# A change to a kernel

A Trainium2 kernel in Tile. Each change is traced through the code before it is run; then its result is given, and at the end why.

## The inputs

The reference program's inputs, by name, type and shape:

~~~text
x: float32 [8, 512, 512]
ctx_2048: float32 [8, 64, 512]
mask_BxS2_bk0: bool [8, 64]
L0_ffn_w1: float32 [2048, 512]
L0_ffn_g1: float32 [512]
L0_ffn_w2: float32 [2048, 512]
L0_ffn_g2: float32 [512]
L0_ffn_w3: float32 [512, 2048]
L0_ffn_g3: float32 [2048]
~~~

## The kernel

This version passes the check below. Lines that stand in the diff are not repeated here, as marked.

~~~python
# ... lines 1 to 3 stand in the diff
from concourse import mybir
from concourse._compat import with_exitstack
from concourse.masks import make_identity
# ... lines 7 to 23 stand in the diff
    tc: tile.TileContext,
    x: bass.AP,
    mem: bass.AP,
    mask: bass.AP,
    w1: bass.AP,
    g1: bass.AP,
    w2: bass.AP,
    g2: bass.AP,
    w3: bass.AP,
    g3: bass.AP,
    out: bass.AP,
):
    nc = tc.nc
    B, S, D = x.shape
    M = mem.shape[1]
    H = w1.shape[0]
    NC = S // P
# ... lines 41 to 356 stand in the diff
]
_OUTS = [((8, 512, 512), "float32")]
def kernel(**inputs):
    import numpy as _np
    import concourse.bacc as _bacc
    import concourse.tile as _tile
    from concourse import mybir as _mybir
    from concourse.bass_utils import run_bass_kernel_spmd as _run
    nc = _bacc.Bacc("TRN2", target_bir_lowering=False, num_devices=1)
    arrays, args = {}, []
    for name in _INS:
        a = _np.ascontiguousarray(inputs[name])
        arrays[f"in_{name}_dram"] = a
        args.append(nc.dram_tensor(f"in_{name}_dram", a.shape, _mybir.dt.from_np(a.dtype), kind="ExternalInput").ap())
    for i, (shape, dtype) in enumerate(_OUTS):
        dt = _mybir.dt.from_np(_np.dtype(dtype))
        args.append(nc.dram_tensor(f"out_{i}_dram", shape, dt, kind="ExternalOutput").ap())
    with _tile.TileContext(nc) as tc:
        kernel_body(tc, *args)
    r = _run(nc, [arrays], core_ids=[0])
    return r.results[0]["out_0_dram"]
~~~

## The check

Each version is built for the chip and then run in the instruction-level simulator with its race detector on. The run must end, and the outputs must be finite and agree with the reference within bounds. A version can fail by a data race, a semaphore race, a deadlock, NaN or inf, wrong values, a read of memory that it has not written, or a refusal by the build. The simulator fills memory that was never written with NaN and refuses most reads of bytes that still belong to an earlier tile. Tile gives a tile its slot at its first write; tiles of one tag take their slots in the order in which the code first writes them, while other ready work may be reordered; a deadlock over slots is found when the kernel is built.

## Change 1, to the kernel above

~~~diff
--- before.py
+++ after.py
@@ -1,3 +1,4 @@
+from collections import deque
 from contextlib import ExitStack
 import concourse.bass as bass
 import concourse.tile as tile
@@ -7,17 +8,17 @@
 F32 = mybir.dt.float32
 F16 = mybir.dt.float16
 BF16 = mybir.dt.bfloat16
+I32 = mybir.dt.int32
 U8 = mybir.dt.uint8
 AF = mybir.ActivationFunctionType
 ALU = mybir.AluOpType
 AX = mybir.AxisListType
 P = 128
-OFFSET = 1536.0
-MAGIC = float(2**23 + 0x6600)
 ROUND = float(3 * 2**22)
 LN_EPS = 1e-5
 EPS = 1e-8
 NEG = -1e30
+LN2 = 0.6931471805599453
 @with_exitstack
 def kernel_body(
     ctx: ExitStack,
@@ -41,316 +42,465 @@
     ND = D // P
     NH = H // P
     HC = 512
-    NHC = H // HC
+    HW = 1024
+    NW = H // HW
+    NK = 4
     const = ctx.enter_context(tc.tile_pool(name="const", bufs=1))
     wpool = ctx.enter_context(tc.tile_pool(name="wq", bufs=1))
-    xpool = ctx.enter_context(tc.tile_pool(name="x", bufs=B))
+    big = ctx.enter_context(tc.tile_pool(name="big", bufs=8))
     small = ctx.enter_context(tc.tile_pool(name="small", bufs=4))
-    ps_mm = ctx.enter_context(tc.tile_pool(name="ps_mm", bufs=4, space=bass.MemoryType.PSUM))
-    ps_tr = ctx.enter_context(tc.tile_pool(name="ps_tr", bufs=2, space=bass.MemoryType.PSUM))
-    ps_o = ctx.enter_context(tc.tile_pool(name="ps_o", bufs=2, space=bass.MemoryType.PSUM))
+    fp = ctx.enter_context(tc.tile_pool(name="fp", bufs=2))
+    att = ctx.enter_context(tc.tile_pool(name="att", bufs=2))
+    ps_mm = ctx.enter_context(tc.tile_pool(name="ps_mm", bufs=3, space=bass.MemoryType.PSUM))
+    ps_o = ctx.enter_context(tc.tile_pool(name="ps_o", bufs=1, space=bass.MemoryType.PSUM))
+    ps_a = ctx.enter_context(tc.tile_pool(name="ps_a", bufs=1, space=bass.MemoryType.PSUM))
+    def bcast(ap, shape):
+        return ap.rearrange("p (n o) -> p n o", o=1).broadcast_to(shape)
     ident = const.tile([P, P], F32, name="ident")
     make_identity(nc, ident)
-    ident_h = const.tile([P, P], F16, name="ident_h")
-    nc.vector.tensor_copy(ident_h, ident)
     ident_b = const.tile([P, P], BF16, name="ident_b")
     nc.vector.tensor_copy(ident_b, ident)
     mean_w = const.tile([P, P], F32, name="mean_w")
     nc.vector.memset(mean_w, 1.0 / (H * D))
+    ones = const.tile([2, P], F32, name="ones")
+    nc.vector.memset(ones, 1.0)
     neg_half = const.tile([P, NC], F32, name="neg_half")
     nc.vector.memset(neg_half, -0.5)
-    mask_u8 = const.tile([P, B, M], U8, name="mask_u8")
-    nc.gpsimd.dma_start(
-        mask_u8.rearrange("p b m -> p (b m)"),
-        mask.rearrange("b m -> (b m)").partition_broadcast(P),
-    )
-    keep = const.tile([P, B, M], F32, name="keep")
-    nc.vector.tensor_copy(keep, mask_u8)
+    round_c = const.tile([P, 1], F32, name="round_c")
+    nc.vector.memset(round_c, ROUND)
+    alpha = const.tile([P, 3], F32, name="alpha")
     mask_bias = const.tile([P, B, M], F32, name="mask_bias")
-    nc.vector.tensor_scalar(mask_bias, keep, -NEG, NEG, ALU.mult, ALU.add)
     valid = const.tile([P, B], F32, name="valid")
-    nc.vector.tensor_reduce(valid, keep, AX.X, ALU.max)
+    g_bc = const.tile([P, 2, D], F32, name="g_bc")
+    g3_bc = const.tile([P, H], F32, name="g3_bc")
     w1T = wpool.tile([P, ND, H], BF16, name="w1T")
     w2T = wpool.tile([P, ND, H], BF16, name="w2T")
     w3T = wpool.tile([P, NH, D], BF16, name="w3T")
-    w_mean = const.tile([P, 3], F32, name="w_mean")
-    alpha = const.tile([P, 3], F32, name="alpha")
-    xs = []
+    def masks():
+        mask_u8 = const.tile([P, B, M], U8, name="mask_u8")
+        nc.gpsimd.dma_start(
+            mask_u8.rearrange("p b m -> p (b m)"),
+            mask.rearrange("b m -> (b m)").partition_broadcast(P),
+        )
+        keep = att.tile([P, D], F32, tag="t", name="keep")
+        keep = keep.rearrange("p (b m) -> p b m", m=M)
+        nc.vector.tensor_copy(keep, mask_u8)
+        nc.vector.tensor_scalar(mask_bias, keep, -NEG, NEG, ALU.mult, ALU.add)
+        nc.vector.tensor_reduce(valid, keep, AX.X, ALU.max)
     def rsqrt(dst, src, n):
         nc.gpsimd.tensor_tensor(dst, src, neg_half[:, :n], ALU.pow)
-    with (
-        tc.tile_pool(name="raw", bufs=5) as rawp,
-        tc.tile_pool(name="att", bufs=2) as attp,
-        tc.tile_pool(name="att3", bufs=3) as att3,
-    ):
-        def load_x(b):
-            xt = xpool.tile([P, NC, D], F32, tag="x", name=f"x_{b}")
-            nc.gpsimd.dma_start(xt, x[b].rearrange("(p c) d -> p c d", c=NC))
-            mt = attp.tile([M, D], F32, tag="mem", name=f"mem_{b}", bufs=3)
-            nc.gpsimd.dma_start(mt, mem[b])
-            xs.append(xt)
-            return mt
-        def scores(b, mt):
-            xt = xs[b]
-            mTp = ps_tr.tile([P, ND, M], F32, tag="tr", name=f"mTp_{b}")
+    raw = {}
+    def load_w(i):
+        w = (w1, w2, w3)[i]
+        raw[i] = []
+        for k in range(NK):
+            t = big.tile([P, H], F32, tag="big", name=f"raw_{i}_{k}")
+            if i < 2:
+                rows = w[k * (H // NK) : (k + 1) * (H // NK), :]
+                nc.sync.dma_start(
+                    t.rearrange("p (j d) -> p j d", d=D), rows.rearrange("(j p) d -> p j d", p=P)
+                )
+            else:
+                nc.sync.dma_start(t, w[k * P : (k + 1) * P, :])
+            raw[i].append(t)
+    def quantise_w(i):
+        part = small.tile([P, NK], F32, tag="part", name=f"part_{i}")
+        for k in range(NK):
+            if k % 2:
+                nc.vector.tensor_reduce(
+                    part[:, k : k + 1], raw[i][k], AX.X, ALU.add, apply_absolute_value=True
+                )
+            else:
+                size = fp.tile([P, H], BF16, tag="hT", name=f"size_{i}_{k}", bufs=3)
+                nc.scalar.activation(size, raw[i][k], AF.Abs, accum_out=part[:, k : k + 1])
+            yield
+        tot = small.tile([P, 1], F32, tag="tot", name=f"tot_{i}")
+        nc.vector.tensor_reduce(tot, part, AX.X, ALU.add)
+        pm = ps_a.tile([P, 1], F32, tag="a", name=f"pm_{i}")
+        nc.tensor.matmul(pm, mean_w, tot, start=True, stop=True)
+        s = small.tile([P, 1], F32, tag="w_mean", name=f"w_mean_{i}")
+        nc.vector.tensor_copy(s, pm)
+        inv = small.tile([P, 1], F32, tag="inv", name=f"inv_{i}")
+        nc.vector.tensor_scalar(inv, s, EPS, None, ALU.add)
+        nc.vector.reciprocal(inv, inv)
+        yield
+        for k in range(NK):
+            t = raw[i][k]
+            nc.scalar.activation(t, t, AF.Tanh, scale=inv)
+            q = fp.tile([P, H], BF16, tag="hT", name=f"tq_{i}_{k}", bufs=3)
+            nc.vector.tensor_scalar(q, t, ROUND, -ROUND, ALU.add, ALU.add)
+            if i < 2:
+                pt = ps_mm.tile([P, ND, NK, P], BF16, tag="mm", name=f"pw_{i}_{k}")
+                for d in range(ND):
+                    for j in range(NK):
+                        at = j * D + d * P
+                        nc.tensor.transpose(pt[:, d, j, :], q[:, at : at + P], ident_b)
+                wT = (w1T, w2T)[i]
+                nc.vector.tensor_copy(
+                    wT[:, :, k * HC : (k + 1) * HC], pt.rearrange("p d j h -> p d (j h)")
+                )
+            else:
+                nc.sync.dma_start_transpose(w3T[:, :, k * P : (k + 1) * P], q)
+            if k == 0:
+                arctanh(i, s)
+            yield
+    def arctanh(i, s):
+        def t1(name, dt=F32):
+            return small.tile([P, 1], dt, tag="at_" + name, name=f"at_{name}_{i}", bufs=2)
+        den, y = t1("den"), t1("y")
+        nc.vector.tensor_scalar(den, s, -1.0, 1.0, ALU.mult, ALU.add)
+        rd = t1("rd")
+        nc.vector.reciprocal(rd, den)
+        nc.vector.scalar_tensor_tensor(y, s, 1.0, rd, ALU.add, ALU.mult)
+        ki, mi = t1("ki", I32), t1("mi", I32)
+        nc.vector.tensor_scalar(ki, y.bitcast(I32), 23, None, ALU.logical_shift_right)
+        nc.vector.tensor_scalar(
+            mi, y.bitcast(I32), 0x7FFFFF, 0x3F800000, ALU.bitwise_and, ALU.bitwise_or
+        )
+        kf = t1("kf")
+        nc.vector.tensor_copy(kf, ki)
+        nc.vector.tensor_scalar(kf, kf, -127.0, 0.5 * LN2, ALU.add, ALU.mult)
+        m = mi.bitcast(F32)
+        mp = t1("mp")
+        nc.vector.tensor_scalar(mp, m, 1.0, None, ALU.add)
+        nc.vector.reciprocal(mp, mp)
+        u = t1("u")
+        nc.vector.scalar_tensor_tensor(u, m, -1.0, mp, ALU.add, ALU.mult)
+        low, high = t1("low"), t1("high")
+        nc.vector.tensor_scalar(low, s, 0.25, None, ALU.is_lt)
+        nc.vector.tensor_scalar(high, s, 0.25, None, ALU.is_ge)
+        nc.vector.tensor_tensor(kf, kf, high, ALU.mult)
+        nc.vector.tensor_tensor(u, u, high, ALU.mult)
+        nc.vector.scalar_tensor_tensor(u, s, low, u, ALU.mult, ALU.add)
+        u2, ser = t1("u2"), t1("ser")
+        nc.vector.tensor_tensor(u2, u, u, ALU.mult)
+        nc.vector.tensor_scalar(ser, u2, 1.0 / 15, None, ALU.mult)
+        for n in (13, 11, 9, 7, 5, 3):
+            nc.vector.scalar_tensor_tensor(ser, ser, 1.0 / n, u2, ALU.add, ALU.mult)
+        nc.vector.scalar_tensor_tensor(ser, ser, 1.0, u, ALU.add, ALU.mult)
+        nc.vector.tensor_tensor(ser, ser, kf, ALU.add)
+        rt = t1("rt")
+        rsqrt(rt, den, 1)
+        nc.vector.scalar_tensor_tensor(ser, rt, 0.0, ser, ALU.mult, ALU.add)
+        nc.vector.tensor_scalar(alpha[:, i : i + 1], ser, 1.0 / 127, None, ALU.mult)
+    xs, mts = {}, {}
+    att_state = {}
+    def load_x(b):
+        mt = att.tile([P, D], F32, tag="mem", name=f"mem_{b}")
+        for half in range(2):
+            nc.sync.dma_start(mt[half * M : (half + 1) * M, :], mem[b])
+        mts[b] = mt
+        xt = big.tile([P, NC, D], F32, tag="big", name=f"x_{b}")
+        nc.sync.dma_start(xt, x[b].rearrange("(p c) d -> p c d", c=NC))
+        xs[b] = xt
+    def pre(b):
+        mt, xt = mts[b], xs[b]
+        amax = small.tile([P, 1], F32, tag="amax", name=f"amax_{b}")
+        nc.vector.tensor_reduce(amax, mt, AX.X, ALU.max, apply_absolute_value=True)
+        pr = ps_a.tile([1, P], F32, tag="a", name=f"pam_{b}")
+        nc.tensor.transpose(pr, amax, ident)
+        top = small.tile([1, 1], F32, tag="top", name=f"top_{b}")
+        nc.vector.tensor_reduce(top, pr, AX.X, ALU.max)
+        nc.vector.tensor_scalar(top, top, 2e-38, None, ALU.max)
+        nc.vector.tensor_scalar(
+            top.bitcast(I32), top.bitcast(I32), 0x7F800000, None, ALU.bitwise_and
+        )
+        pe = ps_a.tile([P, 1], F32, tag="a", name=f"pe_{b}")
+        nc.tensor.matmul(pe, ones[0:1, :], top, start=True, stop=True)
+        inv = small.tile([P, 1], F32, tag="minv", name=f"minv_{b}")
+        nc.vector.reciprocal(inv, pe)
+        scale = small.tile([P, 1], F32, tag="mscale", name=f"mscale_{b}")
+        nc.vector.tensor_scalar(scale, pe, float(D) ** -0.5, None, ALU.mult)
+        ve = small.tile([P, 1], F32, tag="ve", name=f"ve_{b}")
+        nc.vector.tensor_scalar(ve, pe, valid[:, b : b + 1], None, ALU.mult)
+        ms = att.tile([P, 2, D], F16, tag="ms", name=f"ms_{b}")
+        nc.scalar.activation(ms[:, 0, :], mt, AF.Copy, scale=inv)
+        nc.vector.scalar_tensor_tensor(ms[:, 1, :], mt, inv, ms[:, 0, :], ALU.mult, ALU.subtract)
+        mT = att.tile([P, 2 * ND, M], F16, tag="mT", name=f"mT_{b}")
+        nc.sync.dma_start_transpose(mT, ms[0:M, :, :].rearrange("p s d -> p (s d)"))
+        mT = mT.rearrange("p (s d) m -> p d s m", s=2)
+        yield
+        mv = small.tile([P, NC, 2], F32, tag="mv", name=f"mv_{b}")
+        for c in range(NC):
+            st = small.tile([P, 6], F32, tag="st", name=f"st_{b}_{c}")
+            nc.vector.bn_stats(st, xt[:, c, :])
+            nc.vector.bn_aggr(mv[:, c, :], st)
+            if c % 2:
+                yield
+        var = small.tile([P, NC], F32, tag="var", name=f"var_{b}")
+        nc.vector.tensor_scalar(var, mv[:, :, 1], LN_EPS, None, ALU.add)
+        rstd = small.tile([P, NC], F32, tag="rstd", name=f"rstd_{b}")
+        rsqrt(rstd, var, NC)
+        shift = small.tile([P, NC], F32, tag="shift", name=f"shift_{b}")
+        nc.vector.scalar_tensor_tensor(shift, mv[:, :, 0], -1.0, rstd, ALU.mult, ALU.mult)
+        psc = ps_a.tile([P, NC, 2, M], F32, tag="a", name=f"psc_{b}")
+        for c in range(NC):
+            t = att.tile([P, D], F32, tag="t", name=f"t_{b}_{c}")
+            nc.scalar.activation(
+                t, xt[:, c, :], AF.Identity, bias=shift[:, c : c + 1], scale=rstd[:, c : c + 1]
+            )
+            xh = att.tile([P, 2, D], F16, tag="xh", name=f"xh_{b}_{c}")
+            nc.scalar.copy(xh[:, 0, :], t)
+            nc.gpsimd.tensor_tensor(xh[:, 1, :], t, xh[:, 0, :], ALU.subtract)
+            xT = att.tile([P, 2 * ND, P], F16, tag="xT", name=f"xT_{b}_{c}")
+            nc.sync.dma_start_transpose(xT, xh.rearrange("p s d -> p (s d)"))
+            for n in range(2 * ND):
+                nc.tensor.matmul(
+                    psc[:, c, :, :].rearrange("p s m -> p (s m)"),
+                    xT[:, n, :],
+                    mT[:, n % ND, :, :],
+                    start=(n == 0),
+                    stop=(n == 2 * ND - 1),
+                )
+            yield
+        sc = att.tile([P, NC, M], F32, tag="sc", name=f"sc_{b}")
+        bias_b = mask_bias[:, b : b + 1, :].broadcast_to([P, NC, M])
+        nc.vector.scalar_tensor_tensor(sc, psc[:, :, 0, :], scale, bias_b, ALU.mult, ALU.add)
+        nc.vector.scalar_tensor_tensor(sc, psc[:, :, 1, :], scale, sc, ALU.mult, ALU.add)
+        mx = small.tile([P, NC], F32, tag="mx", name=f"mx_{b}")
+        nc.vector.tensor_reduce(mx, sc, AX.X, ALU.max)
+        nc.vector.tensor_tensor(sc, sc, bcast(mx, [P, NC, M]), ALU.subtract)
+        att_state[b] = (ms, sc, ve)
+        yield
+    def expo(b):
+        ms, sc, ve = att_state[b]
+        pr = att.tile([P, NC, M], F32, tag="pr", name=f"pr_{b}")
+        nc.scalar.activation(pr, sc, AF.Exp)
+        att_state[b] = (ms, pr, ve)
+    x_sum = {}
+    def post(b):
+        ms, pr, ve = att_state.pop(b)
+        xt = xs[b]
+        rs = small.tile([P, NC], F32, tag="rs", name=f"rs_{b}")
+        nc.vector.tensor_reduce(rs, pr, AX.X, ALU.add)
+        nc.vector.reciprocal(rs, rs)
+        nc.vector.tensor_scalar(rs, rs, ve, None, ALU.mult)
+        ph = att.tile([P, NC, 2, M], F16, tag="ph", name=f"ph_{b}")
+        nc.scalar.copy(ph[:, :, 0, :], pr)
+        nc.vector.tensor_tensor(ph[:, :, 1, :], pr, ph[:, :, 0, :], ALU.subtract)
+        pT = att.tile([P, NC, P], F16, tag="pT", name=f"pT_{b}")
+        nc.sync.dma_start_transpose(pT, ph.rearrange("p c s m -> p (c s m)"))
+        xsum = small.tile([P, NC], F32, tag="xsum", name=f"xsum_{b}")
+        yield
+        for c in range(NC):
+            po = ps_a.tile([P, D], F32, tag="a", name=f"pr_{b}_{c}")
+            for s in range(2):
+                nc.tensor.matmul(po, pT[:, c, :], ms[:, s, :], start=(s == 0), stop=(s == 1))
+            nc.vector.scalar_tensor_tensor(
+                xt[:, c, :], po, rs[:, c : c + 1], xt[:, c, :], ALU.mult, ALU.add,
+                accum_out=xsum[:, c : c + 1],
+            )
+            yield
+        x_sum[b] = xsum
+    ready = {}
+    def quantise_x(b):
+        xt, xsum = xs[b], x_sum.pop(b)
+        nmean = small.tile([P, NC], F32, tag="nmean", name=f"nmean_{b}")
+        nc.vector.tensor_scalar(nmean, xsum, -1.0 / D, None, ALU.mult)
+        for half in range(2):
+            u = f"{b}_{half}"
+            ss = small.tile([P, 2], F32, tag="xss", name=f"xss_{u}")
+            am = small.tile([P, 2, 2], F32, tag="am", name=f"am_{u}")
+            zs = []
+            for i in range(2):
+                c = 2 * half + i
+                xm = fp.tile([P, 1, D], F32, tag="xm", name=f"xm_{b}_{c}")
+                nc.scalar.activation(
+                    xm[:, 0, :], xt[:, c, :], AF.Identity, bias=nmean[:, c : c + 1]
+                )
+                sq = fp.tile([P, HW], BF16, tag="sq", name=f"xsq_{b}_{c}", bufs=1)
+                nc.scalar.activation(
+                    sq[:, :D], xm[:, 0, :], AF.Square, accum_out=ss[:, i : i + 1]
+                )
+                z = fp.tile([P, 2, D], F32, tag="z", name=f"z_{b}_{c}")
+                nc.gpsimd.tensor_tensor(z, xm.broadcast_to([P, 2, D]), g_bc, ALU.mult)
+                nc.vector.tensor_reduce(
+                    am[:, i, :], z, AX.X, ALU.max, apply_absolute_value=True
+                )
+                zs.append(z)
+                yield
+            rr = small.tile([P, 2], F32, tag="rr", name=f"rr_{u}")
+            nc.vector.tensor_scalar(rr, ss, EPS / D, LN_EPS * EPS, ALU.mult, ALU.add)
+            nc.vector.scalar_tensor_tensor(rr, ss, 1.0 / D, rr, ALU.mult, ALU.add)
+            rsqrt(rr, rr, 2)
+            rb = bcast(rr, [P, 2, 2])
+            nc.vector.tensor_tensor(am, am, rb, ALU.mult)
+            nc.vector.tensor_scalar(am, am, 1e-4, None, ALU.max)
+            qs = small.tile([P, 2, 2], F32, tag="qs", name=f"qs_{u}")
+            nc.vector.reciprocal(qs, am)
+            nc.vector.scalar_tensor_tensor(qs, qs, 127.0, rb, ALU.mult, ALU.mult)
+            fac = small.tile([P, 2, 2], F32, tag="fac", name=f"fac_{u}", bufs=5)
+            nc.vector.tensor_tensor(
+                fac, am,
+                alpha[:, 0:2].rearrange("p (o n) -> p o n", o=1).broadcast_to([P, 2, 2]),
+                ALU.mult,
+            )
+            yield
+            for i in range(2):
+                c = 2 * half + i
+                z = zs[i]
+                for g in range(2):
+                    nc.scalar.activation(
+                        z[:, g, :], z[:, g, :], AF.Identity, bias=round_c, scale=qs[:, i, g : g + 1]
+                    )
+                zq = z.rearrange("p g d -> p (g d)").bitcast(BF16)[:, : 2 * D]
+                nc.gpsimd.tensor_scalar(
+                    zq, z.rearrange("p g d -> p (g d)"), 1.0, -ROUND, ALU.mult, ALU.add
+                )
+                zT = fp.tile([P, 2 * ND, P], BF16, tag="zT", name=f"zT_{b}_{c}", bufs=5)
+                nc.sync.dma_start_transpose(zT, zq)
+                ready[b, c] = (zT, fac[:, i, :])
+                yield
+    pending = deque()
+    def down_quarter(state, q):
+        b, c, hT, hfac, po = state
+        for n in range(q * NH // 4, (q + 1) * NH // 4):
+            nc.tensor.matmul(po, hT[:, n, :], w3T[:, n, :], start=(n == 0), stop=(n == NH - 1))
+    def down_end(state):
+        b, c, hT, hfac, po = state
+        xt = xs[b][:, c, :]
+        nc.vector.scalar_tensor_tensor(xt, po, hfac, xt, ALU.mult, ALU.add)
+        if b == B - 1:
+            nc.sync.dma_start(out[b].rearrange("(p c) d -> p c d", c=NC)[:, c, :], xt)
+        elif c == NC - 1:
+            nc.sync.dma_start(out[b].rearrange("(p c) d -> p c d", c=NC), xs[b])
+    def up(b, c, between):
+        zT, fac = ready.pop((b, c))
+        u = f"{b}_{c}"
+        h = big.tile([P, H], F32, tag="big", name=f"h_{u}")
+        ss = small.tile([P, NW], F32, tag="ss", name=f"ss_{u}")
+        am = small.tile([P, NW], F32, tag="ham", name=f"ham_{u}")
+        def linear(g, j):
+            ps = ps_mm.tile([P, HW], F32, tag="mm", name=f"p{g}_{u}_{j}")
+            wT = (w1T, w2T)[g]
             for d in range(ND):
-                nc.tensor.transpose(mTp[:, d, :], mt[:, d * P : (d + 1) * P], ident[:M, :M])
-            mT = attp.tile([P, ND, M], F32, tag="mT", name=f"mT_{b}")
-            nc.scalar.copy(mT, mTp)
-            mv = small.tile([P, NC, 2], F32, tag="mv", name=f"mv_{b}")
-            for c in range(NC):
-                st = small.tile([P, 6], F32, tag="st", name=f"st_{b}_{c}")
-                nc.vector.bn_stats(st, xt[:, c, :])
-                nc.vector.bn_aggr(mv[:, c, :], st)
-            var = small.tile([P, NC], F32, tag="var", name=f"var_{b}")
-            nc.vector.tensor_scalar(var, mv[:, :, 1], LN_EPS, None, ALU.add)
-            rstd = small.tile([P, NC], F32, tag="rstd", name=f"rstd_{b}")
-            rsqrt(rstd, var, NC)
-            psc = ps_mm.tile([P, NC, M], F32, tag="mm", name=f"psc_{b}")
-            for c in range(NC):
-                xl = att3.tile([P, D], F32, tag="xl", name=f"xl_{b}_{c}")
-                nc.vector.tensor_scalar(
-                    xl, xt[:, c, :], mv[:, c, 0:1], rstd[:, c : c + 1], ALU.subtract, ALU.mult
-                )
-                xTp = ps_tr.tile([P, ND, P], F32, tag="tr", name=f"xTp_{b}_{c}")
-                for d in range(ND):
-                    nc.tensor.transpose(xTp[:, d, :], xl[:, d * P : (d + 1) * P], ident)
-                xT = att3.tile([P, ND, P], F32, tag="xT", name=f"xT_{b}_{c}")
-                nc.scalar.copy(xT, xTp)
-                for d in range(ND):
+                for k in range(HW // HC):
+                    at = j * HW + k * HC
                     nc.tensor.matmul(
-                        psc[:, c, :], xT[:, d, :], mT[:, d, :], start=(d == 0), stop=(d == ND - 1)
+                        ps[:, k * HC : (k + 1) * HC], zT[:, g * ND + d, :], wT[:, d, at : at + HC],
+                        start=(d == 0), stop=(d == ND - 1),
                     )
-            sc = attp.tile([P, NC, M], F32, tag="sc", name=f"sc_{b}")
-            bias_b = mask_bias[:, b : b + 1, :].broadcast_to([P, NC, M])
-            nc.vector.scalar_tensor_tensor(sc, psc, float(D) ** -0.5, bias_b, ALU.mult, ALU.add)
-            mx = small.tile([P, NC], F32, tag="mx", name=f"mx_{b}")
-            nc.vector.tensor_reduce(mx, sc, AX.X, ALU.max)
-            nc.vector.tensor_tensor(
-                sc, sc, mx.rearrange("p (c o) -> p c o", o=1).broadcast_to([P, NC, M]), ALU.subtract
+            return ps
+        def gate(j, pa):
+            sil = fp.tile([P, HW], F32, tag="sil", name=f"sil_{u}_{j}")
+            nc.scalar.activation(sil, pa, AF.Silu, scale=fac[:, 0:1])
+            return sil
+        def combine(j, pb, sil):
+            cols = slice(j * HW, (j + 1) * HW)
+            nc.vector.scalar_tensor_tensor(h[:, cols], pb, fac[:, 1:2], sil, ALU.mult, ALU.mult)
+            sq = fp.tile([P, HW], BF16, tag="sq", name=f"sq_{u}_{j}", bufs=1)
+            nc.scalar.activation(sq, h[:, cols], AF.Square, accum_out=ss[:, j : j + 1])
+            nc.gpsimd.tensor_tensor(h[:, cols], h[:, cols], g3_bc[:, cols], ALU.mult)
+            nc.vector.tensor_reduce(
+                am[:, j : j + 1], h[:, cols], AX.X, ALU.max, apply_absolute_value=True
             )
-            pr = attp.tile([P, NC, M], F32, tag="pr", name=f"pr_{b}")
-            nc.scalar.activation(pr, sc, AF.Exp)
-            sm = small.tile([P, NC], F32, tag="sm", name=f"sm_{b}")
-            nc.vector.tensor_reduce(sm, pr, AX.X, ALU.add)
-            rs = small.tile([P, NC], F32, tag="rs", name=f"rs_{b}")
-            nc.vector.reciprocal(rs, sm)
-            nc.vector.tensor_scalar(rs, rs, valid[:, b : b + 1], None, ALU.mult)
-            return b, mt, pr, rs
-        def readout(b, mt, pr, rs):
-            xt = xs[b]
-            pTp = ps_tr.tile([M, NC, P], F32, tag="tr", name=f"pTp_{b}")
-            for c in range(NC):
-                nc.tensor.transpose(pTp[:, c, :], pr[:, c, :], ident)
-            pT = attp.tile([M, NC, P], F32, tag="pT", name=f"pT_{b}")
-            nc.scalar.copy(pT, pTp)
-            for c in range(NC):
-                po = ps_o.tile([P, D], F32, tag="o", name=f"pr_{b}_{c}")
-                nc.tensor.matmul(po, pT[:, c, :], mt, start=True, stop=True)
-                nc.vector.scalar_tensor_tensor(
-                    xt[:, c, :], po, rs[:, c : c + 1], xt[:, c, :], ALU.mult, ALU.add
-                )
-        NK = 4
-        raw = {}
-        def load_w(i):
-            w = (w1, w2, w3)[i]
-            raw[i] = []
-            for k in range(NK):
-                t = rawp.tile([P, H * D // P // NK], F32, tag="raw", name=f"raw_{i}_{k}")
-                if i < 2:
-                    rows = w[k * (H // NK) : (k + 1) * (H // NK), :]
-                    nc.sync.dma_start(
-                        t.rearrange("p (j d) -> p j d", d=D),
-                        rows.rearrange("(j p) d -> p j d", p=P),
-                    )
-                else:
-                    nc.sync.dma_start(t, w[k * P : (k + 1) * P, :])
-                raw[i].append(t)
-        def mean_abs(i):
-            part = small.tile([P, NK], F32, tag="part", name=f"part_{i}")
-            for k in range(NK):
-                size = attp.tile([P, raw[i][k].shape[1]], BF16, tag="tq", name=f"size_{i}_{k}")
-                nc.scalar.activation(size, raw[i][k], AF.Abs, accum_out=part[:, k : k + 1])
-            tot = small.tile([P, 1], F32, tag="tot", name=f"tot_{i}")
-            nc.vector.tensor_reduce(tot, part, AX.X, ALU.add)
-            pm = ps_mm.tile([P, 1], F32, tag="mm", name=f"pm_{i}")
-            nc.tensor.matmul(pm, mean_w, tot, start=True, stop=True)
-            nc.vector.tensor_copy(w_mean[:, i : i + 1], pm)
-        def ternary(i):
-            inv = small.tile([P, 1], F32, tag="inv", name=f"inv_{i}")
-            nc.vector.tensor_scalar(inv, w_mean[:, i : i + 1], EPS, None, ALU.add)
-            nc.vector.reciprocal(inv, inv)
-            for k in range(NK):
-                t = raw[i][k]
-                nc.scalar.activation(t, t, AF.Tanh, scale=inv)
-                q = attp.tile([P, t.shape[1]], BF16, tag="tq", name=f"tq_{i}_{k}")
-                nc.vector.tensor_scalar(q, t, ROUND, -ROUND, ALU.add, ALU.add)
-                for half in range(2):
-                    pt = ps_tr.tile([P, 8, P], BF16, tag="tr", name=f"pw_{i}_{k}_{half}")
-                    for n in range(8):
-                        if i < 2:
-                            d, j = 2 * half + n // 4, n % 4
-                            at = j * D + d * P
-                        else:
-                            at = (8 * half + n) * P
-                        nc.tensor.transpose(pt[:, n, :], q[:, at : at + P], ident_b)
-                    if i < 2:
-                        wT = (w1T, w2T)[i]
-                        nc.scalar.copy(
-                            wT[:, 2 * half : 2 * half + 2, k * HC : (k + 1) * HC],
-                            pt.rearrange("p (d j) h -> p d (j h)", d=2),
-                        )
-                    else:
-                        nc.scalar.copy(
-                            w3T[:, 8 * half : 8 * half + 8, k * P : (k + 1) * P], pt
-                        )
-        def arctanh():
-            s2 = small.tile([P, 3], F32, name="at_s2")
-            nc.vector.tensor_tensor(s2, w_mean, w_mean, ALU.mult)
-            ser = small.tile([P, 3], F32, name="at_ser")
-            nc.vector.tensor_scalar(ser, s2, 1.0 / 15, None, ALU.mult)
-            for n in (13, 11, 9, 7, 5, 3):
-                nc.vector.scalar_tensor_tensor(ser, ser, 1.0 / n, s2, ALU.add, ALU.mult)
-            nc.vector.scalar_tensor_tensor(ser, ser, 1.0, w_mean, ALU.add, ALU.mult)
-            den = small.tile([P, 3], F32, name="at_den")
-            nc.vector.tensor_scalar(den, w_mean, -1.0, 1.0, ALU.mult, ALU.add)
-            nc.vector.reciprocal(den, den)
-            arg = small.tile([P, 3], F32, name="at_arg")
-            nc.vector.scalar_tensor_tensor(arg, w_mean, 1.0, den, ALU.add, ALU.mult)
-            log = small.tile([P, 3], F32, name="at_log")
-            nc.scalar.activation(log, arg, AF.Ln)
-            low = small.tile([P, 3], F32, name="at_low")
-            nc.vector.tensor_scalar(low, w_mean, 0.25, None, ALU.is_lt)
-            high = small.tile([P, 3], F32, name="at_high")
-            nc.vector.tensor_scalar(high, w_mean, 0.25, 0.5, ALU.is_ge, ALU.mult)
-            nc.vector.tensor_tensor(ser, ser, low, ALU.mult)
-            nc.vector.tensor_tensor(log, log, high, ALU.mult)
-            nc.vector.tensor_tensor(ser, ser, log, ALU.add)
-            nc.vector.tensor_scalar(alpha, ser, 1.0 / 127, None, ALU.mult)
-        mts = [load_x(0), load_x(1)]
-        for i in range(3):
-            load_w(i)
-        weights = {1: (mean_abs, 0), 2: (ternary, 0), 3: (mean_abs, 1), 4: (ternary, 1),
-                   5: (mean_abs, 2), 6: (ternary, 2)}
-        pending = None
-        for b in range(B):
+        if (b, c) == (0, 0):
+            sils = [gate(j, linear(0, j)) for j in range(NW)]
+            for j in range(NW):
+                combine(j, linear(1, j), sils[j])
+                between(2 * j)
+                between(2 * j + 1)
+        else:
+            for j in range(NW):
+                pa = linear(0, j)
+                sil = gate(j, pa)
+                between(2 * j)
+                pb = linear(1, j)
+                combine(j, pb, sil)
+                between(2 * j + 1)
+        sm = small.tile([P, 2], F32, tag="sm", name=f"sm_{u}")
+        nc.vector.tensor_reduce(sm[:, 0:1], ss, AX.X, ALU.add)
+        nc.vector.tensor_reduce(sm[:, 1:2], am, AX.X, ALU.max)
+        rr = small.tile([P, 1], F32, tag="hrr", name=f"hrr_{u}")
+        nc.vector.tensor_scalar(rr, sm[:, 0:1], 1.0 / H, EPS, ALU.mult, ALU.add)
+        rsqrt(rr, rr, 1)
+        top = small.tile([P, 1], F32, tag="htop", name=f"htop_{u}")
+        nc.vector.tensor_scalar(top, sm[:, 1:2], rr, 1e-4, ALU.mult, ALU.max)
+        qs = small.tile([P, 1], F32, tag="hqs", name=f"hqs_{u}")
+        nc.vector.reciprocal(qs, top)
+        nc.vector.tensor_scalar(qs, qs, 127.0, rr, ALU.mult, ALU.mult)
+        hfac = small.tile([P, 1], F32, tag="hfac", name=f"hfac_{u}", bufs=6)
+        nc.vector.tensor_tensor(hfac, top, alpha[:, 2:3], ALU.mult)
+        nc.scalar.activation(h, h, AF.Identity, bias=round_c, scale=qs)
+        h2 = h.rearrange("p (j f) -> p j f", j=2)
+        hq = h.bitcast(BF16).rearrange("p (j f) -> p j f", j=2)[:, :, : H // 2]
+        nc.vector.tensor_scalar(hq, h2, -ROUND, None, ALU.add)
+        hT = fp.tile([P, H], BF16, tag="hT", name=f"hT_{u}", bufs=3)
+        hT = hT.rearrange("p (n t) -> p n t", t=P)
+        for j in range(2):
+            nc.sync.dma_start_transpose(hT[:, j * NH // 2 : (j + 1) * NH // 2, :], hq[:, j, :])
+        pending.append((b, c, hT, hfac))
+    def whole(*steps):
+        for s in steps:
+            for _ in s:
+                pass
+    load_x(0)
+    masks()
+    load_w(0)
+    load_w(1)
+    for g, src in enumerate((g1, g2)):
+        nc.gpsimd.dma_start(g_bc[:, g, :], src.partition_broadcast(P))
+    nc.gpsimd.dma_start(g3_bc, g3.partition_broadcast(P))
+    whole(pre(0))
+    expo(0)
+    whole(post(0))
+    whole(quantise_w(0))
+    whole(quantise_w(1))
+    whole(quantise_x(0))
+    load_w(2)
+    load_x(1)
+    def chain(*steps):
+        for g in steps:
+            yield from g
+    def once(f, *a):
+        f(*a)
+        yield
+    def work(b):
+        steps = []
+        if b == 0:
+            steps += [quantise_w(2), pre(1), once(expo, 1)]
+        if b % 2:
             if b + 2 < B:
-                mts.append(load_x(b + 2))
-            state = scores(b, mts[b])
-            if pending is not None:
-                readout(*pending)
-            pending = state
-            if b in weights:
-                step, i = weights[b]
-                step(i)
-        readout(*pending)
-        arctanh()
-    gains = ctx.enter_context(tc.tile_pool(name="gains", bufs=1))
-    g_bc = gains.tile([P, 2, D], F32, name="g_bc")
-    g3_bc = gains.tile([P, H], F32, name="g3_bc")
-    nc.gpsimd.dma_start(g_bc[:, 0, :], g1.partition_broadcast(P))
-    nc.gpsimd.dma_start(g_bc[:, 1, :], g2.partition_broadcast(P))
-    nc.gpsimd.dma_start(g3_bc, g3.partition_broadcast(P))
-    f2 = ctx.enter_context(tc.tile_pool(name="f2", bufs=2))
-    f3 = ctx.enter_context(tc.tile_pool(name="f3", bufs=3))
-    def low_half(t):
-        return t.bitcast(F16).rearrange("p (n two) -> p n two", two=2)[:, :, 0]
-    def quantise_x(b, c):
-        xt = xs[b][:, c, :]
-        u = f"{b}_{c}"
-        st = small.tile([P, 6], F32, tag="st", name=f"fst_{u}")
-        nc.vector.bn_stats(st, xt)
-        mv = small.tile([P, 2], F32, tag="fmv", name=f"fmv_{u}")
-        nc.vector.bn_aggr(mv, st)
-        rr = small.tile([P, 1], F32, tag="rr", name=f"rr_{u}")
-        nc.vector.tensor_scalar(rr, mv[:, 1:2], LN_EPS, EPS, ALU.add, ALU.mult)
-        nc.vector.tensor_tensor(rr, rr, mv[:, 1:2], ALU.add)
-        rsqrt(rr, rr, 1)
-        z = f3.tile([P, 2, D], F32, tag="z", name=f"z_{u}")
-        for g in range(2):
-            nc.vector.scalar_tensor_tensor(
-                z[:, g, :], xt, mv[:, 0:1], g_bc[:, g, :], ALU.subtract, ALU.mult
-            )
-        am = small.tile([P, 2], F32, tag="am", name=f"am_{u}")
-        nc.vector.tensor_reduce(am, z, AX.X, ALU.max, apply_absolute_value=True)
-        nc.vector.tensor_scalar(am, am, rr, 1e-4, ALU.mult, ALU.max)
-        qs = small.tile([P, 2], F32, tag="qs", name=f"qs_{u}")
-        nc.vector.reciprocal(qs, am)
-        nc.vector.tensor_scalar(qs, qs, 127.0, rr, ALU.mult, ALU.mult)
-        fac = small.tile([P, 2], F32, tag="fac", name=f"fac_{u}")
-        nc.vector.tensor_tensor(fac, am, alpha[:, 0:2], ALU.mult)
-        zp = ps_tr.tile([P, 2 * ND, P], F16, tag="tr", name=f"zp_{u}")
-        for g in range(2):
-            nc.vector.tensor_scalar(
-                z[:, g, :], z[:, g, :], qs[:, g : g + 1], MAGIC, ALU.mult, ALU.add
-            )
-            zl = low_half(z[:, g, :])
-            for d in range(ND):
-                nc.tensor.transpose(zp[:, g * ND + d, :], zl[:, d * P : (d + 1) * P], ident_h)
-        zT = f3.tile([P, 2 * ND, P], BF16, tag="zT", name=f"zT_{u}")
-        nc.vector.tensor_scalar(zT, zp, -OFFSET, None, ALU.add)
-        return zT, fac
-    def up(b, c, zT, fac):
-        u = f"{b}_{c}"
-        h = f2.tile([P, H], F32, tag="h", name=f"h_{u}")
-        hg = f2.tile([P, H], F32, tag="hg", name=f"hg_{u}", bufs=3)
-        for j in range(NHC):
-            cols = slice(j * HC, (j + 1) * HC)
-            pa = ps_mm.tile([P, HC], F32, tag="mm", name=f"pa_{u}_{j}")
-            pb = ps_mm.tile([P, HC], F32, tag="mm", name=f"pb_{u}_{j}")
-            for g, (ps, wT) in enumerate(((pa, w1T), (pb, w2T))):
-                for d in range(ND):
-                    nc.tensor.matmul(
-                        ps, zT[:, g * ND + d, :], wT[:, d, cols], start=(d == 0), stop=(d == ND - 1)
-                    )
-            sil = f3.tile([P, HC], F32, tag="sil", name=f"sil_{u}_{j}")
-            nc.scalar.activation(sil, pa, AF.Silu, scale=fac[:, 0:1])
-            nc.vector.scalar_tensor_tensor(h[:, cols], pb, fac[:, 1:2], sil, ALU.mult, ALU.mult)
-            nc.gpsimd.tensor_tensor(hg[:, cols], h[:, cols], g3_bc[:, cols], ALU.mult)
-        ss = small.tile([P, 1], F32, tag="ss", name=f"ss_{u}")
-        nc.scalar.activation(h, h, AF.Square, accum_out=ss)
-        rr = small.tile([P, 1], F32, tag="hrr", name=f"hrr_{u}")
-        nc.vector.tensor_scalar(rr, ss, 1.0 / H, EPS, ALU.mult, ALU.add)
-        rsqrt(rr, rr, 1)
-        am = small.tile([P, 1], F32, tag="ham", name=f"ham_{u}")
-        nc.vector.tensor_reduce(am, hg, AX.X, ALU.max, apply_absolute_value=True)
-        nc.vector.tensor_scalar(am, am, rr, 1e-4, ALU.mult, ALU.max)
-        qs = small.tile([P, 1], F32, tag="hqs", name=f"hqs_{u}")
-        nc.vector.reciprocal(qs, am)
-        nc.vector.tensor_scalar(qs, qs, 127.0, rr, ALU.mult, ALU.mult)
-        hfac = small.tile([P, 1], F32, tag="hfac", name=f"hfac_{u}")
-        nc.vector.tensor_tensor(hfac, am, alpha[:, 2:3], ALU.mult)
-        nc.gpsimd.tensor_scalar(hg, hg, qs, MAGIC, ALU.mult, ALU.add)
-        return hg, hfac
-    def down(b, c, hg, hfac):
-        u = f"{b}_{c}"
-        xt = xs[b][:, c, :]
-        hl = low_half(hg)
-        hT = f2.tile([P, NH, P], BF16, tag="hT", name=f"hT_{u}")
-        po = ps_o.tile([P, D], F32, tag="o", name=f"po_{u}")
-        for half in range(2):
-            hp = ps_tr.tile([P, NH // 2, P], F16, tag="tr", name=f"hp_{u}_{half}")
-            first = half * (NH // 2)
-            for n in range(NH // 2):
-                at = (first + n) * P
-                nc.tensor.transpose(hp[:, n, :], hl[:, at : at + P], ident_h)
-            nc.scalar.add(hT[:, first : first + NH // 2, :], hp, -OFFSET)
-        for n in range(NH):
-            nc.tensor.matmul(po, hT[:, n, :], w3T[:, n, :], start=(n == 0), stop=(n == NH - 1))
-        nc.vector.scalar_tensor_tensor(xt, po, hfac, xt, ALU.mult, ALU.add)
-        if c == NC - 1:
-            nc.sync.dma_start(out[b].rearrange("(p c) d -> p c d", c=NC), xs[b])
-    tiles = [(b, c) for b in range(B) for c in range(NC)]
-    ready = quantise_x(*tiles[0])
-    pending = []
-    for n, t in enumerate(tiles):
-        pending.append((*t, *up(*t, *ready)))
-        if n + 1 < len(tiles):
-            ready = quantise_x(*tiles[n + 1])
-        if len(pending) > 2:
-            down(*pending.pop(0))
-    for p in pending:
-        down(*p)
+                steps.append(pre(b + 2))
+            for k in (b + 1, b + 2):
+                if k < B:
+                    steps.append(once(expo, k))
+        elif b + 2 < B:
+            steps.append(once(load_x, b + 2))
+        if b + 1 < B:
+            steps += [post(b + 1), quantise_x(b + 1)]
+        if b % 2 == 0 and b + 2 < B:
+            steps += [pre(b + 2)]
+            if b + 3 < B:
+                steps.append(once(load_x, b + 3))
+        return chain(*steps)
+    LAG = 2
+    STEPS = {0: 3}
+    for b in range(B):
+        todo = work(b)
+        for c in range(NC):
+            state = None
+            if len(pending) >= LAG:
+                bb, cc, hT, hfac = pending.popleft()
+                po = ps_o.tile([P, D], F32, tag="o", name=f"po_{bb}_{cc}")
+                state = (bb, cc, hT, hfac, po)
+            def between(q):
+                if state is not None:
+                    down_quarter(state, q)
+                    if q == 3:
+                        down_end(state)
+                for _ in range(STEPS.get(b, 2)):
+                    next(todo, None)
+            up(b, c, between)
+        for _ in todo:
+            pass
+    while pending:
+        bb, cc, hT, hfac = pending.popleft()
+        po = ps_o.tile([P, D], F32, tag="o", name=f"po_{bb}_{cc}")
+        state = (bb, cc, hT, hfac, po)
+        for q in range(4):
+            down_quarter(state, q)
+        down_end(state)
 _INS = [
     "x", "ctx_2048", "mask_BxS2_bk0",
     "L0_ffn_w1", "L0_ffn_g1", "L0_ffn_w2", "L0_ffn_g2", "L0_ffn_w3", "L0_ffn_g3",
~~~

### Trace

1. The diff by hunk.
 - Imports and constants: `deque`, `I32` and `LN2` arrive; `MAGIC` and `OFFSET` go.
 - Pools: `big` bufs=8 holds x, raw weights and h; `fp` is new and `att` moves to the top level; PSUM becomes `ps_mm` 3, `ps_o` 1, `ps_a` 1.
 - Weights: quantisation becomes a generator, w3 is transposed by DMA, and arctanh uses bit operations instead of `Ln`.
 - Attention: fp16 high/low pairs and DMA transposes, split into `pre`, `expo` and `post`.
 - FFN: `quantise_x`, 1024-wide `up`, quarter-wise down, bf16 quantised in place.
 - Driver: `work(b)` chains, LAG 2, STEPS {0: 3}.

2. Shapes. `_OUTS` gives B=8, S=512, D=512. `t.rearrange("p (j d) -> p j d", d=D)` with [P, H] and H//NK rows requires H/512 = j = H/D. `down_quarter` with q up to 3 expects NW=2, hence H=2048 and NH=16. `keep` views [P, 512] as B×M, so M=64.

3. PSUM. `ps_mm` [P, 1024] F32 is 4 KiB, two banks, times 3 = 6. `pt` is 4·4·128·2 = 4096 bytes, the same. `ps_o` is one; `ps_a` is one (psc 4·2·64·4 = 2048). The total is 8 banks, exactly the memory.

4. SBUF, bytes per partition, small tiles padded to 32.
 - `big` 8·8192 = 65536; `wq` 3·16384 = 49152.
 - `const`: 512+256+512+512+32+32+32+2048+32+4096+8192+512 = 16768.
 - `fp`: hT 12288, xm 4096, sq 2048, z 8192, zT 10240, sil 8192 = 45056.
 - `att`: t, mem, ms, xh, xT 4096 each = 20480; mT, sc, pr, ph, pT 2048 each = 10240; 30720.
 - `small`: 28 tags of 4, 13 `at_` tags of 2, fac 5, hfac 6 = 149·32 = 4768.
 The sum is 212000. Against about 212,800 that leaves about 800 bytes. It fits, narrowly.

5. Does `big` deadlock at start? The order is x_0, four raw_0, four raw_1: nine tiles for eight slots. raw_1_3 waits for raw_0_0, whose last read is in `quantise_w(0)`, written later. That work, and pre(0)/post(0) before it, takes no `big` slot and needs no raw_1 tile. It can be scheduled while the load waits, so no cycle exists. Later raw_2 and x_1 take slots freed by raw_0 and raw_1. In up(0,0) the slots are x_0, raw_2 ×4, x_1, h_0_0, and `quantise_w(2)` ends in 9 of the 12 steps. At b=2, x_1 leaves in up(2,1), so x_2 to x_5 plus h tiles fit.

6. `ps_a` has one slot, and psc lives across yields. Would another "a" tile be written inside? The chain is sequential; pam and pe are read out before psc; `up` uses only `ps_mm`, and downs use `ps_o`. No overlap.

7. `zT` has five slots. At b=0, `qx(1)` starts after 24 steps; transposes fall at steps 28, 29, 33, 34, in up(0,2), whose last reads precede `between(3)` at step 34. At b=2, load 1 and post 5 come first, so the writes fall at 10, 11, 15, 16, all in up(2,1). Step 16 writes zT_3_3 while zT_2_2, 2_3, 3_0, 3_1, 3_2 are live. It must wait for up(2,2). Does up(2,2) need anything behind it? It reads zT_2_2 and its own fac, both ready; its h, ps_mm and sil slots do not depend on zT_3_3. The wait ends. At b=6 the writes at 9, 10, 14, 15 behave alike.

8. hT, three slots: after up(0,1) two are pending; up(0,2) pops one, reads it through q=3, then writes its own. At most two others are live. tq_2_k uses the tag only during up(0,0), before any hT. `sil` in up(0,0) holds both slots; three `ps_mm` slots serve linear(0,0), (0,1), (1,0). ms, sc and pr pairs: pre(b+2) follows post(b), so two slots suffice.

9. First reads. `alpha[:, 0:2]` is written before quantise_x(0). `alpha[:, 2:3]` is written at about step 6 of up(0,0), and `hfac` reads it after `between(3)`. w3T is complete before the first down in up(0,2). mt gets both halves, so ms has all 128 rows.

10. In-place narrowing. `hq` writes bf16 into the first half of each 4096-byte section of h; reads are at 4i and writes at 2i. The VectorE page of the Trainium skill says the two-port mode splits the outermost dimension; that is j=2, so each port stays in its section. The z version runs on GpSimd in one ascending order. Both fit.

11. Mathematics of attention. xT[p, n, t] with n=(s,d) pairs with `mT[:, n % ND]`; psc gives x·m_hi and x·m_lo, which the two `scale` instructions add. pT rows are (s, m), and mem is duplicated, so both probability halves meet both ms parts. `inv` scales by a power of two and `ve` restores it. Sequential start groups in psc share a bank, but each ends before the next begins. The bits of later starts do not touch finished data, as the PSUM page of the Trainium skill states.

12. arctanh masks with 0x7FFFFF and 0x3F800000, `pre` with 0x7F800000. With s below 0.25, `low` selects s and kf is zeroed. `rt` times 0.0 is finite while s < 1. `rr` in quantise_x equals var(1+EPS)+LN_EPS·EPS, as before.

13. Operands: each VectorE instruction has at most one PSUM tensor; GpSimd touches none. DMA transposes carry 2-byte data with 64 or 128 rows, all on sync, so one stream. The matmul into psc has a flat output of 128 and a moving operand 2×64: counts agree. Whether the builder demands equal rank is not printed. The `accum_out` of `scalar_tensor_tensor` with op1 add is taken as a sum; the Trainium skill does not say.

14. Weighing: no certain fault was found. The riskiest accesses are the tight SBUF total, closed by 212000 against about 212,800, and zT_3_3's wait, closed because up(2,2) needs only `ready` tiles already written. A refusal by the build is the main remaining risk; the forecast is a pass.

Verdict before the run: it passes the check (chance of passing: 73 in 100).

### Result

The version passed the check.

## Why change 1 passed

A near version read memory that it had not written, or went out of bounds:

~~~text
RuntimeError: Attempt to read data for sbuf tensor alpha_97 (id: 12) accessed memory that's partially uninitialized
~~~

From that version to this one:

~~~diff
--- before.py
+++ after.py
@@ -423,9 +423,11 @@
         nc.vector.tensor_tensor(hfac, top, alpha[:, 2:3], ALU.mult)
         nc.scalar.activation(h, h, AF.Identity, bias=round_c, scale=qs)
-        hq = h.bitcast(BF16)[:, :H]
-        nc.vector.tensor_scalar(hq, h, -ROUND, None, ALU.add)
+        h2 = h.rearrange("p (j f) -> p j f", j=2)
+        hq = h.bitcast(BF16).rearrange("p (j f) -> p j f", j=2)[:, :, : H // 2]
+        nc.vector.tensor_scalar(hq, h2, -ROUND, None, ALU.add)
         hT = fp.tile([P, H], BF16, tag="hT", name=f"hT_{u}", bufs=3)
         hT = hT.rearrange("p (n t) -> p n t", t=P)
-        nc.sync.dma_start_transpose(hT, hq)
+        for j in range(2):
+            nc.sync.dma_start_transpose(hT[:, j * NH // 2 : (j + 1) * NH // 2, :], hq[:, j, :])
         pending.append((b, c, hT, hfac))
     def whole(*steps):
@@ -444,6 +446,6 @@
     whole(post(0))
     whole(quantise_w(0))
+    whole(quantise_w(1))
     whole(quantise_x(0))
-    whole(quantise_w(1))
     load_w(2)
     load_x(1)
~~~

The place most easily broken is the driver order. `quantise_x(0)` builds `fac` from `alpha[:, 0:2]`, two columns with separate writers. `arctanh(i, s)` writes `alpha[:, i : i + 1]`, and only from inside `quantise_w(i)`, at `k == 0`. The printed order `whole(quantise_w(0))`, `whole(quantise_w(1))`, `whole(quantise_x(0))` puts both writes ahead of the read. `alpha[:, 2:3]` is safe too: `quantise_w(2)` reaches `arctanh` on the sixth `next(todo, None)` of the twelve in `up(0, 0, between)`, and `hfac` reads the column after the last.

The near version ran `whole(quantise_x(0))` before `whole(quantise_w(1))`. Column 0 had been written and column 1 had not, so the message says `alpha_97` is "partially uninitialized". It names the tensor, not the reading instruction; `fac` is the likely reader, being the only use of `alpha[:, 0:2]`. Tile takes dependencies from the accesses as the code issues them, so a later write cannot order an earlier read; the code and the message decide the case. The `hq` lines and the transpose into `hT` also differ, but they touch `h` and `hT`, not `alpha`. A chip run is not run.

The trace in hindsight. The forecast was right. Step 9 decided it with "`alpha[:, 0:2]` is written before quantise_x(0)", though it did not quote the driver lines. Recounted: 149 small slots, 212000 bytes and about 800 spare, eight PSUM banks, and zT writes at 28, 29, 33, 34, at 10, 11, 15, 16, and at 9, 10, 14, 15. Step 10 rested on a guess about GpSimd's element order for the in-place `zq` write. The result settles, for the build and simulator, step 13's flat psc output and step 14's tight space. It also shows that step 13's `accum_out` sum agrees with the reference.

To carry over. When a reorder moves a producer that fills one column of a shared tile, check that every column the first reader slices has its writer earlier in the code.
